# A change to a kernel

A Trainium2 kernel in Tile for eight cores. Each change is traced through the code before it is run; then its result is given, and at the end why.

## The inputs

From the reference program:

~~~python
kernel_name = 'mk_adj_resnorm_d2_adj_r2_ea862b'
~~~

The reference program's inputs, by name, type and shape, before any split over the cores:

~~~text
x: bfloat16 [4096, 256]
adj: bfloat16 [4096, 4096]
L0_gnn_W1: bfloat16 [256, 256]
L0_gnn_b1: bfloat16 [256]
L0_gnn_asrc1: bfloat16 [256]
L0_gnn_adst1: bfloat16 [256]
L0_gnn_W2: bfloat16 [256, 256]
L0_gnn_b2: bfloat16 [256]
L0_gnn_asrc2: bfloat16 [256]
L0_gnn_adst2: bfloat16 [256]
L1_gnn_wq0: bfloat16 [256, 256]
L1_gnn_bq0: bfloat16 [256]
L1_gnn_wk0: bfloat16 [256, 256]
L1_gnn_bk0: bfloat16 [256]
L1_gnn_wv0: bfloat16 [256, 256]
L1_gnn_bv0: bfloat16 [256]
L1_gnn_wres: bfloat16 [256, 256]
L1_gnn_bres: bfloat16 [256]
L1_gnn_wq1: bfloat16 [256, 256]
L1_gnn_bq1: bfloat16 [256]
L1_gnn_wk1: bfloat16 [256, 256]
L1_gnn_bk1: bfloat16 [256]
L1_gnn_wv1: bfloat16 [256, 256]
L1_gnn_bv1: bfloat16 [256]
~~~

## The kernel

This version passes the check below.

~~~python
from contextlib import ExitStack
import concourse.bass as bass
import concourse.tile as tile
from concourse import mybir
BF = mybir.dt.bfloat16
F32 = mybir.dt.float32
ALU = mybir.AluOpType
ACTF = mybir.ActivationFunctionType
AX = mybir.AxisListType
GROUPS = [list(range(8))]
SAFE = 30.0
XW = 272
def input_shard_spec():
    return {"adj": (("core_a", "core_b", "hbm"), None)}
def kernel(tc, ins, outs):
    with ExitStack() as es:
        _body(tc, tc.nc, ins, outs[0], es)
def _weave(fg, bg, per):
    bg = iter(bg)
    for _ in fg:
        for _ in range(per):
            f = next(bg, None)
            if f is not None:
                f()
    for f in bg:
        f()
def _body(tc, nc, ins, out, es):
    V, S, G, T = nc.vector, nc.scalar, nc.gpsimd, nc.tensor
    keep = es.enter_context(tc.sbuf_pool(name="keep", bufs=1))
    work = es.enter_context(tc.sbuf_pool(name="work", bufs=2))
    ps_big = es.enter_context(tc.psum_pool(name="ps_big", bufs=2))
    ps_tp = es.enter_context(tc.psum_pool(name="ps_tp", bufs=2))
    ps_mi = es.enter_context(tc.psum_pool(name="ps_mi", bufs=2))
    def K(shape, dt, name):
        return keep.tile(shape, dt, name=name)
    def tp_tile():
        return ps_tp.tile([128, 1024], BF, name="tp")
    def mi_tile():
        return ps_mi.tile([128, 512], F32, name="mi")
    def big_tile():
        return ps_big.tile([128, 1024], F32, name="big")
    adjT = K([128, 4, 8, 512], BF, "adjT")
    h1a = [K([128, 8, XW], BF, f"h1a{r}") for r in range(4)]
    ssa = K([128, 8, 8], F32, "ssa")
    ident = K([128, 128], BF, "ident")
    ones = K([128, 128], BF, "ones")
    xown = K([128, 4, XW], BF, "xown")
    x1f = K([128, 4, 256], F32, "x1f")
    h1s = K([128, 4, XW], BF, "h1s")
    x1s = K([128, 4, XW], BF, "x1s")
    x1Ts = K([128, 4, 2, 128], BF, "x1Ts")
    epsc = K([128, 4], F32, "epsc")
    V.memset(epsc[:], -0.5)
    pid = nc.sync.partition_id()
    G.memset(ident[:], 0.0)
    G.affine_select(out=ident[:], in_=ident[:], compare_op=ALU.not_equal, fill=1.0, base=0,
                    pattern=[[-1, 128]], channel_multiplier=1)
    G.memset(ones[:], 1.0)
    g_mask = ExitStack()
    gat = g_mask.enter_context(tc.sbuf_pool(name="gat", bufs=1))
    g_x = ExitStack()
    gx = g_x.enter_context(tc.sbuf_pool(name="gx", bufs=1))
    g_st = ExitStack()
    early = g_st.enter_context(tc.sbuf_pool(name="early", bufs=1, side="right"))
    stage = g_st.enter_context(tc.sbuf_pool(name="stage", bufs=3, side="right"))
    defer1 = g_st.enter_context(tc.sbuf_pool(name="defer1", bufs=16, side="right"))
    mask = gat.tile([128, 4, 8, 512], BF, name="mask")
    xall = gx.tile([128, 8, 4, XW], BF, name="xall")
    def load_w(name, pool=keep):
        t = pool.tile([128, 2, 256], BF, name="w_" + name)
        nc.sync.dma_start(out=t[:], in_=ins[name].rearrange("(c p) d -> p c d", p=128))
        return t
    def load_row(name):
        t = K([128, 256], BF, "r_" + name)
        G.memset(t[:], 0.0)
        nc.sync.dma_start(out=t[0:1, :], in_=ins[name][:].unsqueeze(0))
        return t
    def load_bc(name):
        t = early.tile([128, 256], BF, name="bc_" + name)
        nc.sync.dma_start(out=t[:], in_=ins[name][:].partition_broadcast(128))
        return t
    def load_col(name):
        t = K([128, 2], BF, "c_" + name)
        nc.sync.dma_start(out=t[:], in_=ins[name].rearrange("(c p) -> p c", p=128), allow_slow_non_contiguous=True)
        return t
    nc.sync.dma_start(out=xown[:, :, 0:256],
                      in_=ins["x"][bass.ds(pid * 512, 512), :].rearrange("(r p) d -> p r d", p=128))
    G.memset(xown[:, :, 256:XW], 1.0)
    W1 = load_w("L0_gnn_W1")
    a1s, a1d = load_bc("L0_gnn_asrc1"), load_bc("L0_gnn_adst1")
    G.memset(xall[:, :, :, 256:257], 1.0)
    stages = []
    W = {}
    for R in range(8):
        st = stage.tile([128, 4, 512], BF, name="st")
        nc.sync.dma_start(out=st[:], in_=ins["adj"].rearrange("(r p) j -> p r j", p=128)[:, :, R * 512:(R + 1) * 512])
        nc.sync.dma_start(out=xall[:, R, :, 0:256],
                          in_=ins["x"][R * 512:(R + 1) * 512, :].rearrange("(r p) d -> p r d", p=128))
        stages.append(st)
        if R == 0:
            adiag = early.tile([128, 4, 128], BF, name="adiag")
            for r in range(4):
                nc.sync.dma_start(out=adiag[:, r, :],
                                  in_=ins["adj"][r * 128:(r + 1) * 128, bass.ds(pid * 512 + r * 128, 128)])
        if R == 1:
            W2 = load_w("L0_gnn_W2")
            a2s, a2d = load_bc("L0_gnn_asrc2"), load_bc("L0_gnn_adst2")
            b1r, b1c, b2r = load_row("L0_gnn_b1"), load_col("L0_gnn_b1"), load_row("L0_gnn_b2")
        if R == 3:
            wq = [load_w(f"L1_gnn_wq{i}", early) for i in range(2)]
            wk = [load_w(f"L1_gnn_wk{i}", early) for i in range(2)]
            bqc = [load_col(f"L1_gnn_bq{i}") for i in range(2)]
        if R == 4:
            wv = [load_w(f"L1_gnn_wv{i}", early) for i in range(2)]
            wres = load_w("L1_gnn_wres", early)
            bvr = [load_row(f"L1_gnn_bv{i}") for i in range(2)]
            bresr = load_row("L1_gnn_bres")
    def score_vectors(Wm, a_s, a_d, tag):
        wc = K([128, 2, 2], F32, "wc" + tag)
        for c in range(2):
            for k, a in enumerate((a_s, a_d)):
                junk = work.tile([128, 256], F32, name="y4", bufs=4)
                V.scalar_tensor_tensor(out=junk[:], in0=Wm[:, c, :], scalar=1.0, in1=a[:], op0=ALU.mult,
                                       op1=ALU.mult, accum_out=wc[:, c, k:k + 1])
        hi = K([128, 2, 2], BF, "whi" + tag)
        lo = K([128, 2, 2], BF, "wlo" + tag)
        V.tensor_copy(out=hi[:], in_=wc[:])
        V.tensor_tensor(out=lo[:], in0=wc[:], in1=hi[:], op=ALU.subtract)
        rep = K([128, 2, 2, 128], BF, "wrep" + tag)
        for k, t in enumerate((hi, lo)):
            for c in range(2):
                V.tensor_scalar(out=rep[:, k, c, :], in0=ones[:], scalar1=t[:, c, 1:2], scalar2=None, op0=ALU.mult)
        return hi, lo, rep
    def score_cols(hi, lo, xTc, dst):
        ps = mi_tile()
        n = 0
        for c in range(2):
            for t in (hi, lo):
                T.matmul(ps[:, 0:2], xTc(c), t[:, c, :], start=(n == 0), stop=(n == 3))
                n += 1
        V.tensor_copy(out=dst, in_=ps[:, 0:2])
    def tpose(src):
        tp = tp_tile()
        for c in range(2):
            T.transpose(tp[:, c * 128:(c + 1) * 128], src[:, c * 128:(c + 1) * 128], ident[:])
        return tp[:, 0:256].rearrange("p (c r) -> p c r", c=2)
    def ecopy(eng, out, in_):
        if eng is S:
            S.copy(out=out, in_=in_)
        else:
            eng.tensor_copy(out=out, in_=in_)
    def gather(cc, sem, dst, src):
        inc = cc.remote_dma_broadcast_einops(dst, src, remote_sem=sem, repeat="R p f -> S p R f")
        cc.wait_inc(sem, inc, acquire=[dst])
    def flatT(t):
        return t.rearrange("p c i -> p (c i)")
    cc_stack = ExitStack()
    cc = cc_stack.enter_context(tc.collective(
        replica_groups=GROUPS, sems=5, shared_outs=[ssa[:]] + [t[:] for t in h1a]))
    sems = list(cc.sems)
    hi1, lo1, rep1 = score_vectors(W1, a1s, a1d, "1")
    xoT = early.tile([128, 4, 2, 128], BF, name="xoT")
    for r in range(4):
        ecopy(S, xoT[:, r], tpose(xown[:, r, :]))
    sc1 = K([128, 4, 2], F32, "sc1")
    for r in range(4):
        score_cols(hi1, lo1, lambda c: xoT[:, r, c, :], sc1[:, r, :])
    ss_send = K([128, 8], F32, "ss_send")
    V.memset(ss_send[:], 0.0)
    V.tensor_copy(out=ss_send[:, 0:4], in_=sc1[:, :, 0])
    V.tensor_copy(out=ss_send[:, 4:8], in_=sc1[:, :, 1])
    gather(cc, sems[0], ssa[:], ss_send[:])
    adj0 = K([128, 4], F32, "adj0")
    for r in range(4):
        junk = work.tile([128, 256], F32, name="y4", bufs=4)
        V.scalar_tensor_tensor(out=junk[:, 0:128], in0=adiag[:, r, :], scalar=1.0, in1=ident[:], op0=ALU.mult,
                               op1=ALU.mult, accum_out=adj0[:, r:r + 1])
    V.tensor_scalar(out=adj0[:], in0=adj0[:], scalar1=0.0, scalar2=None, op0=ALU.is_equal)
    def gat_factors(sc, xT4, rep, tag):
        ps = mi_tile()
        n = 0
        for c in range(2):
            for k in range(2):
                T.matmul(ps[:], rep[:, k, c, :], xT4[:, :, c, :], start=(n == 0), stop=(n == 3))
                n += 1
        Gt = gat.tile([128, 512], BF, name="G" + tag)
        S.activation(out=Gt[:], in_=ps[:], func=ACTF.Exp, scale=0.8)
        ug = K([128, 3, 4], F32, "ug" + tag)
        S.activation(out=ug[:, 0, :], in_=sc[:, :, 0], func=ACTF.Exp)
        S.activation(out=ug[:, 1, :], in_=sc[:, :, 0], func=ACTF.Exp, scale=0.2)
        S.activation(out=ug[:, 2, :], in_=sc[:, :, 1], func=ACTF.Exp, scale=0.8)
        V.tensor_tensor(out=ug[:, 0, :], in0=ug[:, 0, :], in1=ug[:, 2, :], op=ALU.mult)
        V.tensor_tensor(out=ug[:, 0, :], in0=ug[:, 0, :], in1=ug[:, 1, :], op=ALU.max)
        V.tensor_tensor(out=ug[:, 0, :], in0=ug[:, 0, :], in1=adj0[:], op=ALU.mult)
        Dg = gat.tile([128, 4, 128], BF, name="Dg" + tag)
        for r in range(4):
            V.tensor_scalar(out=Dg[:, r, :], in0=ident[:], scalar1=ug[:, 0, r:r + 1], scalar2=None, op0=ALU.mult)
        return Gt, Dg
    def guard(maxes, tag):
        m = K([128, 1], F32, "gm" + tag)
        V.tensor_reduce(out=m[:], in_=maxes, axis=AX.X, op=ALU.max)
        ok = K([128, 1], BF, "gok" + tag)
        V.tensor_scalar(out=ok[:], in0=m[:], scalar1=SAFE, scalar2=None, op0=ALU.is_le)
        ps = mi_tile()
        T.matmul(ps[:, 0:1], ones[:], ok[:], start=True, stop=True)
        bad = K([128, 1], mybir.dt.int32, "gbad" + tag)
        V.tensor_scalar(out=bad[:], in0=ps[:, 0:1], scalar1=127.5, scalar2=None, op0=ALU.is_lt)
        return nc.values_load(bad[0:1, 0:1], min_val=0, max_val=1)
    def true_max_gat(Z, sc, hl, x_own, x_of, lateP):
        a = work.tile([128, 512], F32, name="slow_a", bufs=1)
        sd = work.tile([128, 3, 4], F32, name="slow_s", bufs=1)
        nm = work.tile([128, 3, 4], F32, name="slow_m", bufs=1)
        V.tensor_copy(out=sd[:, 0, :], in_=sc[:, :, 1])
        V.tensor_scalar(out=sd[:, 1, :], in0=sc[:, :, 1], scalar1=0.2, scalar2=None, op0=ALU.mult)
        V.tensor_tensor(out=sd[:, 2, :], in0=sc[:, :, 0], in1=sc[:, :, 1], op=ALU.add)
        V.scalar_tensor_tensor(out=sd[:, 2, :], in0=sd[:, 2, :], scalar=0.2, in1=sd[:, 2, :], op0=ALU.mult, op1=ALU.max)
        V.tensor_scalar(out=nm[:, 0, :], in0=sd[:, 2, :], scalar1=-1.0, scalar2=None, op0=ALU.mult)
        def steps(use):
            with tc.For_i(0, 8) as R:
                bc = mi_tile()
                for r in range(4):
                    for q in range(2):
                        dg = work.tile([128, 128], BF, name="slow_d", bufs=2)
                        V.tensor_scalar(out=dg[:], in0=ident[:], scalar1=hl[q][:, r, bass.ds(R, 1)], scalar2=None,
                                        op0=ALU.mult)
                        T.matmul(bc[:, r * 128:(r + 1) * 128], ones[:], dg[:], start=(q == 0), stop=(q == 1))
                for rt in range(4):
                    S.activation(out=a[:], in_=bc[:], func=ACTF.Identity, bias=sd[:, 1, rt:rt + 1], scale=0.2)
                    V.scalar_tensor_tensor(out=a[:], in0=bc[:], scalar=sd[:, 0, rt:rt + 1], in1=a[:], op0=ALU.add,
                                           op1=ALU.max)
                    tp = tp_tile()
                    for r in range(4):
                        m = work.tile([128, 128], BF, name="slow_d", bufs=2)
                        V.tensor_copy(out=m[:], in_=mask[:, r, bass.ds(R, 1), rt * 128:(rt + 1) * 128]
                                      .rearrange("p a i -> p (a i)"))
                        T.transpose(tp[:, r * 128:(r + 1) * 128], m[:], ident[:])
                    pen = work.tile([128, 512], BF, name="E", bufs=3)
                    V.tensor_scalar(out=pen[:], in0=tp[:, 0:512], scalar1=-1.0, scalar2=1e30, op0=ALU.add, op1=ALU.mult)
                    V.tensor_tensor(out=a[:], in0=a[:], in1=pen[:], op=ALU.add)
                    use(R, rt)
        def row_max(R, rt):
            V.tensor_reduce(out=nm[:, 1, rt:rt + 1], in_=a[:], axis=AX.X, op=ALU.max, negate=True)
            V.tensor_tensor(out=nm[:, 0, rt:rt + 1], in0=nm[:, 0, rt:rt + 1], in1=nm[:, 1, rt:rt + 1], op=ALU.min)
        steps(row_max)
        V.tensor_tensor(out=nm[:, 2, :], in0=sd[:, 2, :], in1=nm[:, 0, :], op=ALU.add)
        S.activation(out=nm[:, 2, :], in_=nm[:, 2, :], func=ACTF.Exp)
        V.tensor_tensor(out=nm[:, 2, :], in0=nm[:, 2, :], in1=adj0[:], op=ALU.mult)
        for P in lateP:
            V.memset(P[:], 0.0)
        for rt in range(4):
            Zr = Z[rt // 2][:, rt % 2, 0:257]
            if rt >= 2:
                T.matmul(Zr, ident[:], x_own[:, rt, 0:257], start=False, stop=True)
            dg = work.tile([128, 128], BF, name="slow_d", bufs=2)
            V.tensor_scalar(out=dg[:], in0=ident[:], scalar1=nm[:, 2, rt:rt + 1], scalar2=None, op0=ALU.mult)
            T.matmul(Zr, dg[:], x_own[:, rt, 0:257], start=True, stop=False)
        def add_keys(R, rt):
            P = work.tile([128, 512], BF, name="E", bufs=3)
            S.activation(out=P[:], in_=a[:], func=ACTF.Exp, bias=nm[:, 0, rt:rt + 1], scale=1.0)
            tp = tp_tile()
            for r in range(4):
                T.transpose(tp[:, r * 128:(r + 1) * 128], P[:, r * 128:(r + 1) * 128], ident[:])
            PT = work.tile([128, 8, 128], BF, name="PT", bufs=3)
            V.tensor_copy(out=PT[:, 0:4, :], in_=tp[:, 0:512].rearrange("p (k i) -> p k i", k=4))
            for r in range(4):
                T.matmul(Z[rt // 2][:, rt % 2, 0:257], PT[:, r, :], x_of(r, R), start=False, stop=False)
        steps(add_keys)
        for rt in range(2):
            T.matmul(Z[0][:, rt, 0:257], lateP[0][:, 0:128], x_own[:, rt, 0:257], start=False, stop=True)
    def edge_tile(n, Gt, u, v, r, R, pool, bufs=None):
        E = work.tile([128, 512], BF, name="E", bufs=3)
        V.tensor_scalar(out=E[:], in0=Gt[:], scalar1=u, scalar2=v, op0=ALU.mult, op1=ALU.max)
        P = pool.tile([128, 512], BF, name="Pm", **({} if bufs is None else dict(bufs=bufs)))
        eng = G if n % 5 in (1, 3) else V
        eng.tensor_tensor(out=P[:], in0=E[:], in1=mask[:, r, R, :], op=ALU.mult)
        return P
    def edge_mm(Z, P, rts, x, stop):
        for rt in rts:
            T.matmul(Z[rt // 2][:, rt % 2, 0:257], P[:, rt * 128:(rt + 1) * 128], x, start=False, stop=stop)
    G1, Dg1 = gat_factors(sc1, xoT, rep1, "1")
    uv1 = K([128, 2, 8, 4], F32, "uv1")
    S.activation(out=uv1[:, 0], in_=ssa[:, :, 0:4], func=ACTF.Exp)
    S.activation(out=uv1[:, 1], in_=ssa[:, :, 0:4], func=ACTF.Exp, scale=0.2)
    def z_start(Dg, xo):
        Z = [big_tile().rearrange("p (a b) -> p a b", a=2) for _ in range(2)]
        for r in range(4):
            T.matmul(Z[r // 2][:, r % 2, 0:257], Dg[:, r, :], xo[:, r, 0:257], start=True, stop=False)
        return Z
    Z = z_start(Dg1, xown)
    late, lateP = [], []
    gmx1 = K([128, 1], F32, "gmx1")
    V.tensor_reduce(out=gmx1[:], in_=ssa[:], axis=AX.XY, op=ALU.max, apply_absolute_value=True)
    bad1 = guard(gmx1[:], "1")
    def adj_block(R, rr):
        tp = tp_tile().rearrange("p (a i) -> p a i", a=2)
        for k in range(2):
            r = rr * 2 + k
            for rt in range(4):
                T.transpose(tp[:, k, rt * 128:(rt + 1) * 128], stages[R][:, rt, r * 128:(r + 1) * 128], ident[:])
        S.copy(out=adjT[:, rr * 2:rr * 2 + 2, R, :], in_=tp)
        V.tensor_scalar(out=mask[:, rr * 2:rr * 2 + 2, R, :], in0=adjT[:, rr * 2:rr * 2 + 2, R, :], scalar1=0.0,
                        scalar2=None, op0=ALU.not_equal)
    adj_block(0, 0)
    for n in range(32):
        R, r = n // 4, n % 4
        if n % 2 == 0 and n < 30:
            adj_block((n + 2) // 4, (n + 2) % 4 // 2)
        P = edge_tile(n, G1, uv1[:, 0, R, r:r + 1], uv1[:, 1, R, r:r + 1], r, R, defer1)
        x = xall[:, R, r, 0:257]
        if n < 16:
            edge_mm(Z, P, range(4), x, False)
        else:
            edge_mm(Z, P, (0, 1), x, n == 31)
            lateP.append(P)
            late.append(lambda P=P, x=x, n=n: edge_mm(Z, P, (2, 3), x, n == 31))
    def split_scores(src):
        hb = work.tile([128, 8], BF, name="slow_b", bufs=1)
        hl = [work.tile([128, 4, 8], F32, name=f"slow_h{q}", bufs=1) for q in range(2)]
        for r in range(4):
            V.tensor_copy(out=hb[:], in_=src(r))
            V.tensor_copy(out=hl[0][:, r, :], in_=hb[:])
            V.tensor_tensor(out=hl[1][:, r, :], in0=src(r), in1=hl[0][:, r, :], op=ALU.subtract)
        return hl
    with tc.If(bad1):
        true_max_gat(Z, sc1, split_scores(lambda r: ssa[:, :, r]), xown,
                     lambda r, R: xall[:, bass.ds(R, 1), r, 0:257].rearrange("p a d -> p (a d)"), lateP)
    hi2, lo2, rep2 = score_vectors(W2, a2s, a2d, "2")
    def gat_out(Zs, rts, ZTs):
        Zns = []
        for r in rts:
            Zr = Zs[r // 2][:, r % 2, :]
            rl = work.tile([128, 1], F32, name="rl", bufs=4)
            V.reciprocal(out=rl[:], in_=Zr[:, 256:257])
            Zn = work.tile([128, 256], BF, name="Zn4", bufs=4)
            S.activation(out=Zn[:], in_=Zr[:, 0:256], func=ACTF.Copy, scale=rl[:])
            Zns.append(Zn)
        yield
        for Zn in Zns:
            ZT = work.tile([128, 2, 128], BF, name="ZT4", bufs=4)
            ecopy(V, ZT[:], tpose(Zn))
            ZTs.append(ZT)
        yield
    sc2 = K([128, 4, 2], F32, "sc2")
    h1T = K([128, 4, 2, 128], BF, "h1T")
    b1cf = K([128, 2], F32, "b1cf")
    V.tensor_copy(out=b1cf[:], in_=b1c[:])
    G.memset(h1s[:, :, 256:XW], 1.0)
    def epilogue1(rts):
        ZTs = []
        yield from gat_out(Z, rts, ZTs)
        for r, ZT in zip(rts, ZTs):
            ps2 = mi_tile()
            for o in range(2):
                for c in range(2):
                    T.matmul(ps2[:, o * 128:(o + 1) * 128], W1[:, c, o * 128:(o + 1) * 128], ZT[:, c, :],
                             start=(c == 0), stop=(c == 1))
                S.activation(out=h1T[:, r, o, :], in_=ps2[:, o * 128:(o + 1) * 128], func=ACTF.Relu,
                             bias=b1cf[:, o:o + 1])
            yield
        for r, ZT in zip(rts, ZTs):
            ps = mi_tile()
            T.matmul(ps[:, 0:256], ones[:], b1r[:], start=True, stop=False)
            for c in range(2):
                T.matmul(ps[:, 0:256], ZT[:, c, :], W1[:, c, :], start=False, stop=(c == 1))
            V.tensor_scalar(out=h1s[:, r, 0:256], in0=ps[:, 0:256], scalar1=0.0, scalar2=None, op0=ALU.max)
            yield
        for r in rts:
            score_cols(hi2, lo2, lambda c: h1T[:, r, c, :], sc2[:, r, :])
            V.tensor_copy(out=h1s[:, r, 258:259], in_=sc2[:, r, 0:1])
            V.tensor_tensor(out=h1s[:, r, 259:260], in0=sc2[:, r, 0:1], in1=h1s[:, r, 258:259], op=ALU.subtract)
            gather(cc, sems[1 + r], h1a[r][:], h1s[:, r, :])
            yield
    _weave(epilogue1((0, 1)), late, 2)
    A, qb, wvT, bvb = [], [], [], []
    def transposed_w(w, name):
        t = K([128, 2, 256], BF, name)
        tp = tp_tile()
        for ci in range(2):
            for co in range(2):
                T.transpose(tp[:, (ci * 2 + co) * 128:(ci * 2 + co + 1) * 128], w[:, co, ci * 128:(ci + 1) * 128], ident[:])
        S.copy(out=t[:], in_=tp[:, 0:512].rearrange("p (c o) -> p c o", c=2))
        return t
    def prep():
        for i in range(2):
            At = K([128, 2, 256], BF, f"A{i}")
            for c in range(2):
                ps = mi_tile()
                for o in range(2):
                    T.matmul(ps[:, 0:256], wq[i][:, o, c * 128:(c + 1) * 128], wk[i][:, o, :], start=(o == 0),
                             stop=(o == 1))
                S.mul(out=At[:, c, :], in_=ps[:, 0:256], mul=1.0 / 16.0)
            A.append(At)
            q = K([128, 2], F32, f"qb{i}")
            for c in range(2):
                ps = mi_tile()
                for o in range(2):
                    T.matmul(ps[:, 0:1], wk[i][:, o, c * 128:(c + 1) * 128], bqc[i][:, o:o + 1], start=(o == 0),
                             stop=(o == 1))
                S.mul(out=q[:, c:c + 1], in_=ps[:, 0:1], mul=1.0 / 16.0)
            qb.append(q)
            b = K([128, 256], F32, f"bvb{i}")
            ps = mi_tile()
            T.matmul(ps[:, 0:256], ones[:], bvr[i][:], start=True, stop=True)
            S.copy(out=b[:], in_=ps[:, 0:256])
            bvb.append(b)
            wvT.append(transposed_w(wv[i], f"wvT{i}"))
    for _ in epilogue1((2, 3)):
        pass
    prep()
    wresT = transposed_w(wres, "wresT")
    cc_stack.close()
    g_st.close()
    g_x.close()
    x1p = es.enter_context(tc.sbuf_pool(name="x1p", bufs=1, side="right", reuse_waits="tile"))
    x1a = [x1p.tile([128, 8, XW], BF, name=f"x1a{r}") for r in range(4)]
    x1Ta = [x1p.tile([128, 8, 2, 128], BF, name=f"x1Ta{r}") for r in range(4)]
    cc = cc_stack.enter_context(tc.collective(
        replica_groups=GROUPS, sems=8, shared_outs=[t[:] for t in x1a + x1Ta]))
    sems = list(cc.sems)
    g_d2 = ExitStack()
    defer2 = g_d2.enter_context(tc.sbuf_pool(name="defer2", bufs=16, reuse_waits="tile"))
    G2, Dg2 = gat_factors(sc2, h1T, rep2, "2")
    uv2 = K([128, 2, 4, 8], F32, "uv2")
    Z2 = z_start(Dg2, h1s)
    late2, lateP2 = [], []
    gmx2 = K([128, 5], F32, "gmx2")
    V.tensor_reduce(out=gmx2[:, 4:5], in_=sc2[:, :, 1], axis=AX.X, op=ALU.max, apply_absolute_value=True)
    for r in range(4):
        sv = work.tile([128, 8], F32, name="sv")
        V.tensor_tensor(out=sv[:], in0=h1a[r][:, :, 258], in1=h1a[r][:, :, 259], op=ALU.add)
        V.tensor_reduce(out=gmx2[:, r:r + 1], in_=sv[:], axis=AX.X, op=ALU.max, apply_absolute_value=True)
        if r == 3:
            bad2 = guard(gmx2[:], "2")
        S.activation(out=uv2[:, 0, r, :], in_=sv[:], func=ACTF.Exp)
        S.activation(out=uv2[:, 1, r, :], in_=sv[:], func=ACTF.Exp, scale=0.2)
        for R in range(8):
            n = r * 8 + R
            P = edge_tile(n, G2, uv2[:, 0, r, R:R + 1], uv2[:, 1, r, R:R + 1], r, R, defer2)
            x = h1a[r][:, R, 0:257]
            if n < 16:
                edge_mm(Z2, P, range(4), x, False)
            else:
                edge_mm(Z2, P, (0, 1), x, n == 31)
                lateP2.append(P)
                late2.append(lambda P=P, x=x, n=n: edge_mm(Z2, P, (2, 3), x, n == 31))
    with tc.If(bad2):
        hl2 = [work.tile([128, 4, 8], F32, name=f"slow_h{q}", bufs=1) for q in range(2)]
        for r in range(4):
            for q in range(2):
                V.tensor_copy(out=hl2[q][:, r, :], in_=h1a[r][:, :, 258 + q])
        true_max_gat(Z2, sc2, hl2, h1s,
                     lambda r, R: h1a[r][:, bass.ds(R, 1), 0:257].rearrange("p a d -> p (a d)"), lateP2)
    def rstd(rs, mv, n):
        V.tensor_scalar(out=rs[:, 0, 0:n], in0=mv, scalar1=1e-5, scalar2=None, op0=ALU.add)
        G.tensor_tensor(out=rs[:, 1, 0:n], in0=rs[:, 0, 0:n], in1=epsc[:, 0:n], op=ALU.pow)
    def make_q(i, xTr, q):
        ps = mi_tile()
        for o in range(2):
            for c in range(2):
                T.matmul(ps[:, o * 128:(o + 1) * 128], A[i][:, c, o * 128:(o + 1) * 128], xTr[:, c, :],
                         start=(c == 0), stop=(c == 1))
            V.tensor_scalar(out=q[:, o, :], in0=ps[:, o * 128:(o + 1) * 128], scalar1=qb[i][:, o:o + 1],
                            scalar2=None, op0=ALU.add)
    qT0 = K([128, 4, 2, 128], BF, "qT0")
    res = K([128, 4, 256], F32, "res")
    G.memset(x1s[:, :, 256:XW], 1.0)
    def epilogue2(rts):
        ZTs = []
        yield from gat_out(Z2, rts, ZTs)
        ys = []
        mv = work.tile([128, 4, 2], F32, name="bmv")
        for k, (r, ZT) in enumerate(zip(rts, ZTs)):
            ps = mi_tile()
            T.matmul(ps[:, 0:256], ones[:], b2r[:], start=True, stop=False)
            for c in range(2):
                T.matmul(ps[:, 0:256], ZT[:, c, :], W2[:, c, :], start=False, stop=(c == 1))
            y = work.tile([128, 256], F32, name="y4", bufs=4)
            V.scalar_tensor_tensor(out=y[:], in0=ps[:, 0:256], scalar=0.0, in1=xown[:, r, 0:256], op0=ALU.max, op1=ALU.add)
            ys.append(y)
            yield
        for k, y in enumerate(ys):
            st = work.tile([128, 6], F32, name="bst", bufs=4)
            V.bn_stats(out=st[:], in_=y[:])
            V.bn_aggr(out=mv[:, k, :], in_=st[:])
        rs = work.tile([128, 2, 4], F32, name="brs")
        rstd(rs, mv[:, 0:len(rts), 1], len(rts))
        yield
        for k, r in enumerate(rts):
            V.tensor_scalar(out=x1f[:, r, :], in0=ys[k][:], scalar1=mv[:, k, 0:1], scalar2=rs[:, 1, k:k + 1],
                            op0=ALU.subtract, op1=ALU.mult)
            S.copy(out=x1s[:, r, 0:256], in_=x1f[:, r, :])
            yield
        for r in rts:
            ecopy(V, x1Ts[:, r], tpose(x1s[:, r, :]))
            gather(cc, sems[r], x1Ta[r].rearrange("p R c i -> p R (c i)"), flatT(x1Ts[:, r]))
            yield
        for r in rts:
            make_q(0, x1Ts[:, r], qT0[:, r])
            yield
        for r in rts:
            gather(cc, sems[4 + r], x1a[r][:], x1s[:, r, :])
            ps = mi_tile()
            T.matmul(ps[:, 0:256], ones[:], bresr[:], start=True, stop=False)
            for c in range(2):
                T.matmul(ps[:, 0:256], x1Ts[:, r, c, :], wresT[:, c, :], start=False, stop=(c == 1))
            S.copy(out=res[:, r, :], in_=ps[:, 0:256])
            yield
    _weave(epilogue2((0, 1)), late2, 1)
    fin2 = epilogue2((2, 3))
    for _ in fin2:
        pass
    cc_stack.close()
    g_d2.close()
    g_mask.close()
    att = es.enter_context(tc.sbuf_pool(name="att", bufs=1, reuse_waits="tile"))
    x2a = h1a
    x2Ta = [att.tile([128, 8, 2, 128], BF, name=f"x2Ta{r}") for r in range(4)]
    x2s = att.tile([128, 4, XW], BF, name="x2s")
    x2f = att.tile([128, 4, 256], F32, name="x2f")
    x2Ts = att.tile([128, 4, 2, 128], BF, name="x2Ts")
    qT1 = att.tile([128, 4, 2, 128], BF, name="qT1")
    outs_s = att.tile([128, 4, 256], BF, name="outs_s")
    G.memset(x2s[:, :, 256:XW], 1.0)
    cc = cc_stack.enter_context(tc.collective(
        replica_groups=GROUPS, sems=8, shared_outs=[t[:] for t in x2a + x2Ta]))
    sems = list(cc.sems)
    LAYERS = ((qT0, x1Ta, x1a), (qT1, x2Ta, x2a))
    Ps, stats, Zps = {}, {}, {}
    def scores(i, rt, r):
        qT, xT, _ = LAYERS[i]
        if (i, rt) not in Ps:
            Ps[i, rt] = att.tile([128, 4, 1024], BF, name="P", bufs=4)
            stats[i, rt] = work.tile([128, 2, 4], F32, name="stat", bufs=4)
        P, st = Ps[i, rt], stats[i, rt]
        ps = big_tile()
        for h in range(2):
            for c in range(2):
                T.matmul(ps[:, h * 512:(h + 1) * 512], qT[:, rt, c, :], xT[r][:, h * 4:(h + 1) * 4, c, :],
                         start=(c == 0), stop=(c == 1))
        V.tensor_reduce(out=st[:, 0, r:r + 1], in_=ps[:], axis=AX.X, op=ALU.max, negate=True)
        S.activation(out=P[:, r, :], in_=ps[:], func=ACTF.Exp, bias=st[:, 0, r:r + 1], scale=1.0,
                     accum_out=st[:, 1, r:r + 1])
    def normalise(i, rt):
        P, st = Ps[i, rt], stats[i, rt]
        nm = work.tile([128, 8], F32, name="nm", bufs=4)
        V.tensor_reduce(out=nm[:, 0:1], in_=st[:, 0, :], axis=AX.X, op=ALU.min)
        S.activation(out=nm[:, 1:5], in_=st[:, 0, :], func=ACTF.Exp, bias=nm[:, 0:1], scale=-1.0)
        junk = work.tile([128, 4], F32, name="junk4")
        V.scalar_tensor_tensor(out=junk[:], in0=nm[:, 1:5], scalar=1.0, in1=st[:, 1, :], op0=ALU.mult, op1=ALU.mult,
                               accum_out=nm[:, 5:6])
        V.reciprocal(out=nm[:, 6:7], in_=nm[:, 5:6])
        f = work.tile([128, 4], F32, name="fac", bufs=4)
        V.tensor_scalar(out=f[:], in0=nm[:, 1:5], scalar1=nm[:, 6:7], scalar2=None, op0=ALU.mult)
        for r in range(4):
            if r == 0:
                V.tensor_scalar(out=P[:, r, :], in0=P[:, r, :], scalar1=f[:, r:r + 1], scalar2=None, op0=ALU.mult)
            else:
                G.tensor_scalar(out=P[:, r, :], in0=P[:, r, :], scalar1=f[:, r:r + 1], scalar2=1.0, op0=ALU.mult,
                                op1=ALU.mult)
    PTs = {}
    def turn(i, rt, r):
        tp = tp_tile()
        for R in range(8):
            T.transpose(tp[:, R * 128:(R + 1) * 128], Ps[i, rt][:, r, R * 128:(R + 1) * 128], ident[:])
        PT = work.tile([128, 8, 128], BF, name="PT", bufs=3)
        V.tensor_tensor(out=PT[:], in0=tp.rearrange("p (R i) -> p R i", R=8),
                        in1=adjT[:, r, :, rt * 128:(rt + 1) * 128], op=ALU.add)
        PTs[i, rt, r] = PT
    def mix(i, rt, r):
        xa = LAYERS[i][2]
        if r == 0:
            Zps[i, rt] = mi_tile()
        PT = PTs.pop((i, rt, r))
        for R in range(8):
            T.matmul(Zps[i, rt][:, 0:257], PT[:, R, :], xa[r][:, R, 0:257], start=(r == 0 and R == 0),
                     stop=(r == 3 and R == 7))
    def finish(i, rt):
        Zp = Zps.pop((i, rt))
        Zn = work.tile([128, 256], BF, name="Zn4", bufs=4)
        S.copy(out=Zn[:], in_=Zp[:, 0:256])
        cnt = work.tile([128, 1], F32, name="cnt")
        V.tensor_copy(out=cnt[:], in_=Zp[:, 256:257])
        yield
        ZT = work.tile([128, 2, 128], BF, name="ZT4", bufs=4)
        ecopy(S, ZT[:], tpose(Zn))
        yield
        ps = mi_tile()
        for c in range(2):
            T.matmul(ps[:, 0:256], ZT[:, c, :], wvT[i][:, c, :], start=(c == 0), stop=(c == 1))
        y = work.tile([128, 256], F32, name="y4", bufs=4)
        V.scalar_tensor_tensor(out=y[:], in0=bvb[i][:], scalar=cnt[:], in1=ps[:, 0:256], op0=ALU.mult, op1=ALU.add)
        if i == 0:
            V.scalar_tensor_tensor(out=x2f[:, rt, :], in0=y[:], scalar=0.0, in1=res[:, rt, :], op0=ALU.max, op1=ALU.add)
            S.copy(out=x2s[:, rt, 0:256], in_=x2f[:, rt, :])
            yield
            ecopy(S, x2Ts[:, rt], tpose(x2s[:, rt, :]))
            gather(cc, sems[rt], x2Ta[rt].rearrange("p R c i -> p R (c i)"), flatT(x2Ts[:, rt]))
            gather(cc, sems[4 + rt], x2a[rt][:], x2s[:, rt, :])
            yield
            make_q(1, x2Ts[:, rt], qT1[:, rt])
            V.tensor_tensor(out=x2f[:, rt, :], in0=x2f[:, rt, :], in1=x1f[:, rt, :], op=ALU.add)
            yield
        else:
            x3 = work.tile([128, 256], F32, name="y4", bufs=4)
            V.scalar_tensor_tensor(out=x3[:], in0=y[:], scalar=0.0, in1=x2f[:, rt, :], op0=ALU.max, op1=ALU.add)
            st = work.tile([128, 6], F32, name="bst", bufs=4)
            mv = work.tile([128, 2], F32, name="bmv1")
            V.bn_stats(out=st[:], in_=x3[:])
            V.bn_aggr(out=mv[:], in_=st[:])
            rs = work.tile([128, 2, 4], F32, name="brs")
            rstd(rs, mv[:, 1:2], 1)
            V.tensor_scalar(out=outs_s[:, rt, :], in0=x3[:], scalar1=mv[:, 0:1], scalar2=rs[:, 1, 0:1],
                            op0=ALU.subtract, op1=ALU.mult)
            yield
            inc = cc.remote_dma_broadcast_einops(x1a[rt][:, :, 0:256], outs_s[:, rt, :], remote_sem=sems[rt],
                                                 repeat="R p f -> S p R f")
            cc.wait_inc(sems[rt], inc, acquire=[x1a[rt][:]])
            nc.sync.dma_start(out=out.rearrange("(R r p) d -> r p R d", r=4, p=128)[rt], in_=x1a[rt][:, :, 0:256])
            yield
    for i in range(2):
        if i == 1:
            cc_stack.close()
            cc = cc_stack.enter_context(tc.collective(
                replica_groups=GROUPS, sems=4, shared_outs=[t[:] for t in x1a]))
            sems = list(cc.sems)
        if i == 0:
            order = [(0, 0), (0, 1), (1, 0), (1, 1), (0, 2), (1, 2), (0, 3), (1, 3)]
        else:
            order = [(0, 0), (0, 1), (0, 2), (1, 0), (1, 1), (1, 2), (2, 0), (2, 1), (2, 2), (0, 3), (1, 3), (2, 3)]
        order += [(rt, r) for rt in range(4) for r in range(4) if (rt, r) not in order]
        done = 0
        first = 8 if i == 0 else 10
        def emit_s():
            nonlocal done
            if done < 16:
                rt, r = order[done]
                scores(i, rt, r)
                done += 1
                if all((rt, q) in order[:done] for q in range(4)):
                    normalise(i, rt)
        for _ in range(first):
            emit_s()
        fins = []
        def step():
            if fins and next(fins[0], 0) == 0:
                fins.pop(0)
        for u in range(17):
            emit_s()
            if u < 16:
                turn(i, u // 4, u % 4)
                step()
            if u > 0:
                mix(i, (u - 1) // 4, (u - 1) % 4)
                if u % 4 == 0:
                    fins.append(finish(i, u // 4 - 1))
                step()
        while fins:
            step()
    cc_stack.close()
~~~

## The check

Each version is built for the chip and then run in the instruction-level simulator with its race detector on. The run must end, and the outputs must be finite and agree with the reference within bounds. A version can fail by a data race, a semaphore race, a deadlock, NaN or inf, wrong values, a read of memory that it has not written, or a refusal by the build. The simulator fills memory that was never written with NaN and refuses most reads of bytes that still belong to an earlier tile. Tile gives a tile its slot at its first write; tiles of one tag take their slots in the order in which the code first writes them, while other ready work may be reordered; a deadlock over slots is found when the kernel is built.

## Change 1, to the kernel above

~~~diff
--- before.py
+++ after.py
@@ -41,10 +41,10 @@
         return ps_big.tile([128, 1024], F32, name="big")
     adjT = K([128, 4, 8, 512], BF, "adjT")
     h1a = [K([128, 8, XW], BF, f"h1a{r}") for r in range(4)]
-    ssa = K([128, 8, 8], F32, "ssa")
     ident = K([128, 128], BF, "ident")
     ones = K([128, 128], BF, "ones")
-    xown = K([128, 4, XW], BF, "xown")
+    xown = K([128, 4, 256], BF, "xown")
+    h0s = K([128, 4, XW], BF, "h0s")
     x1f = K([128, 4, 256], F32, "x1f")
     h1s = K([128, 4, XW], BF, "h1s")
     x1s = K([128, 4, XW], BF, "x1s")
@@ -65,7 +65,7 @@
     stage = g_st.enter_context(tc.sbuf_pool(name="stage", bufs=3, side="right"))
     defer1 = g_st.enter_context(tc.sbuf_pool(name="defer1", bufs=16, side="right"))
     mask = gat.tile([128, 4, 8, 512], BF, name="mask")
-    xall = gx.tile([128, 8, 4, XW], BF, name="xall")
+    h0a = [gx.tile([128, 8, XW], BF, name=f"h0a{r}") for r in range(4)]
     def load_w(name, pool=keep):
         t = pool.tile([128, 2, 256], BF, name="w_" + name)
         nc.sync.dma_start(out=t[:], in_=ins[name].rearrange("(c p) d -> p c d", p=128))
@@ -79,66 +79,66 @@
         t = early.tile([128, 256], BF, name="bc_" + name)
         nc.sync.dma_start(out=t[:], in_=ins[name][:].partition_broadcast(128))
         return t
+    def load_wx(name):
+        t = early.tile([128, 2, 258], BF, name="wx_" + name)
+        nc.sync.dma_start(out=t[:, :, 0:256], in_=ins[name].rearrange("(c p) d -> p c d", p=128))
+        return t
     def load_col(name):
         t = K([128, 2], BF, "c_" + name)
         nc.sync.dma_start(out=t[:], in_=ins[name].rearrange("(c p) -> p c", p=128), allow_slow_non_contiguous=True)
         return t
-    nc.sync.dma_start(out=xown[:, :, 0:256],
-                      in_=ins["x"][bass.ds(pid * 512, 512), :].rearrange("(r p) d -> p r d", p=128))
-    G.memset(xown[:, :, 256:XW], 1.0)
-    W1 = load_w("L0_gnn_W1")
-    a1s, a1d = load_bc("L0_gnn_asrc1"), load_bc("L0_gnn_adst1")
-    G.memset(xall[:, :, :, 256:257], 1.0)
+    nc.sync.dma_start(out=xown[:], in_=ins["x"][bass.ds(pid * 512, 512), :].rearrange("(r p) d -> p r d", p=128))
+    W1 = load_wx("L0_gnn_W1")
+    a1s, a1d, b1b = load_bc("L0_gnn_asrc1"), load_bc("L0_gnn_adst1"), load_bc("L0_gnn_b1")
     stages = []
-    W = {}
     for R in range(8):
         st = stage.tile([128, 4, 512], BF, name="st")
         nc.sync.dma_start(out=st[:], in_=ins["adj"].rearrange("(r p) j -> p r j", p=128)[:, :, R * 512:(R + 1) * 512])
-        nc.sync.dma_start(out=xall[:, R, :, 0:256],
-                          in_=ins["x"][R * 512:(R + 1) * 512, :].rearrange("(r p) d -> p r d", p=128))
         stages.append(st)
         if R == 0:
             adiag = early.tile([128, 4, 128], BF, name="adiag")
             for r in range(4):
                 nc.sync.dma_start(out=adiag[:, r, :],
                                   in_=ins["adj"][r * 128:(r + 1) * 128, bass.ds(pid * 512 + r * 128, 128)])
-        if R == 1:
-            W2 = load_w("L0_gnn_W2")
-            a2s, a2d = load_bc("L0_gnn_asrc2"), load_bc("L0_gnn_adst2")
-            b1r, b1c, b2r = load_row("L0_gnn_b1"), load_col("L0_gnn_b1"), load_row("L0_gnn_b2")
-        if R == 3:
-            wq = [load_w(f"L1_gnn_wq{i}", early) for i in range(2)]
-            wk = [load_w(f"L1_gnn_wk{i}", early) for i in range(2)]
-            bqc = [load_col(f"L1_gnn_bq{i}") for i in range(2)]
-        if R == 4:
-            wv = [load_w(f"L1_gnn_wv{i}", early) for i in range(2)]
-            wres = load_w("L1_gnn_wres", early)
-            bvr = [load_row(f"L1_gnn_bv{i}") for i in range(2)]
-            bresr = load_row("L1_gnn_bres")
+    W2 = load_wx("L0_gnn_W2")
+    a2s, a2d, b2b = load_bc("L0_gnn_asrc2"), load_bc("L0_gnn_adst2"), load_bc("L0_gnn_b2")
+    wq = [load_w(f"L1_gnn_wq{i}", early) for i in range(2)]
+    wk = [load_w(f"L1_gnn_wk{i}", early) for i in range(2)]
+    bqc = [load_col(f"L1_gnn_bq{i}") for i in range(2)]
+    wv = [load_w(f"L1_gnn_wv{i}", early) for i in range(2)]
+    wres = load_w("L1_gnn_wres", early)
+    bvr = [load_row(f"L1_gnn_bv{i}") for i in range(2)]
+    bresr = load_row("L1_gnn_bres")
     def score_vectors(Wm, a_s, a_d, tag):
         wc = K([128, 2, 2], F32, "wc" + tag)
         for c in range(2):
             for k, a in enumerate((a_s, a_d)):
                 junk = work.tile([128, 256], F32, name="y4", bufs=4)
-                V.scalar_tensor_tensor(out=junk[:], in0=Wm[:, c, :], scalar=1.0, in1=a[:], op0=ALU.mult,
+                V.scalar_tensor_tensor(out=junk[:], in0=Wm[:, c, 0:256], scalar=1.0, in1=a[:], op0=ALU.mult,
                                        op1=ALU.mult, accum_out=wc[:, c, k:k + 1])
-        hi = K([128, 2, 2], BF, "whi" + tag)
+        wh = K([128, 2, 2], F32, "wh" + tag)
+        wl = K([128, 2, 2], F32, "wl" + tag)
         lo = K([128, 2, 2], BF, "wlo" + tag)
-        V.tensor_copy(out=hi[:], in_=wc[:])
-        V.tensor_tensor(out=lo[:], in0=wc[:], in1=hi[:], op=ALU.subtract)
+        V.tensor_copy(out=Wm[:, :, 256:258], in_=wc[:])
+        V.tensor_tensor(out=lo[:], in0=wc[:], in1=Wm[:, :, 256:258], op=ALU.subtract)
+        V.tensor_copy(out=wh[:], in_=Wm[:, :, 256:258])
+        V.tensor_copy(out=wl[:], in_=lo[:])
         rep = K([128, 2, 2, 128], BF, "wrep" + tag)
-        for k, t in enumerate((hi, lo)):
+        for k in range(2):
             for c in range(2):
-                V.tensor_scalar(out=rep[:, k, c, :], in0=ones[:], scalar1=t[:, c, 1:2], scalar2=None, op0=ALU.mult)
-        return hi, lo, rep
-    def score_cols(hi, lo, xTc, dst):
+                V.tensor_scalar(out=rep[:, k, c, :], in0=ones[:], scalar1=(wh if k == 0 else wl)[:, c, 1:2],
+                                scalar2=None, op0=ALU.mult)
+        return lo, rep
+    def linear(Wm, lo, bb, xT, hs):
         ps = mi_tile()
-        n = 0
         for c in range(2):
-            for t in (hi, lo):
-                T.matmul(ps[:, 0:2], xTc(c), t[:, c, :], start=(n == 0), stop=(n == 3))
-                n += 1
-        V.tensor_copy(out=dst, in_=ps[:, 0:2])
+            T.matmul(ps[:, 0:258], xT[:, c, :], Wm[:, c, :], start=(c == 0), stop=False)
+        for c in range(2):
+            T.matmul(ps[:, 256:258], xT[:, c, :], lo[:, c, :], start=False, stop=(c == 1))
+        V.tensor_tensor(out=hs[:, 0:256], in0=ps[:, 0:256], in1=bb[:], op=ALU.add)
+        V.tensor_copy(out=scores_of(hs), in_=ps[:, 256:258])
+    def scores_of(rows):
+        return rows[..., 258:262].bitcast(F32)
     def tpose(src):
         tp = tp_tile()
         for c in range(2):
@@ -150,33 +150,31 @@
         else:
             eng.tensor_copy(out=out, in_=in_)
     def gather(cc, sem, dst, src):
-        inc = cc.remote_dma_broadcast_einops(dst, src, remote_sem=sem, repeat="R p f -> S p R f")
+        i32 = mybir.dt.int32
+        inc = cc.remote_dma_broadcast_einops(dst.bitcast(i32), src.bitcast(i32), remote_sem=sem,
+                                             repeat="R p f -> S p R f")
         cc.wait_inc(sem, inc, acquire=[dst])
     def flatT(t):
         return t.rearrange("p c i -> p (c i)")
     cc_stack = ExitStack()
     cc = cc_stack.enter_context(tc.collective(
-        replica_groups=GROUPS, sems=5, shared_outs=[ssa[:]] + [t[:] for t in h1a]))
+        replica_groups=GROUPS, sems=8, shared_outs=[t[:] for t in h0a + h1a]))
     sems = list(cc.sems)
-    hi1, lo1, rep1 = score_vectors(W1, a1s, a1d, "1")
+    lo1, rep1 = score_vectors(W1, a1s, a1d, "1")
+    G.memset(h0s[:, :, 256:XW], 1.0)
     xoT = early.tile([128, 4, 2, 128], BF, name="xoT")
     for r in range(4):
-        ecopy(S, xoT[:, r], tpose(xown[:, r, :]))
-    sc1 = K([128, 4, 2], F32, "sc1")
+        ecopy(S if r % 2 else V, xoT[:, r], tpose(xown[:, r, :]))
     for r in range(4):
-        score_cols(hi1, lo1, lambda c: xoT[:, r, c, :], sc1[:, r, :])
-    ss_send = K([128, 8], F32, "ss_send")
-    V.memset(ss_send[:], 0.0)
-    V.tensor_copy(out=ss_send[:, 0:4], in_=sc1[:, :, 0])
-    V.tensor_copy(out=ss_send[:, 4:8], in_=sc1[:, :, 1])
-    gather(cc, sems[0], ssa[:], ss_send[:])
+        linear(W1, lo1, b1b, xoT[:, r], h0s[:, r, :])
+        gather(cc, sems[r], h0a[r][:], h0s[:, r, :])
     adj0 = K([128, 4], F32, "adj0")
     for r in range(4):
         junk = work.tile([128, 256], F32, name="y4", bufs=4)
         V.scalar_tensor_tensor(out=junk[:, 0:128], in0=adiag[:, r, :], scalar=1.0, in1=ident[:], op0=ALU.mult,
                                op1=ALU.mult, accum_out=adj0[:, r:r + 1])
     V.tensor_scalar(out=adj0[:], in0=adj0[:], scalar1=0.0, scalar2=None, op0=ALU.is_equal)
-    def gat_factors(sc, xT4, rep, tag):
+    def gat_g(xT4, rep, tag):
         ps = mi_tile()
         n = 0
         for c in range(2):
@@ -185,6 +183,8 @@
                 n += 1
         Gt = gat.tile([128, 512], BF, name="G" + tag)
         S.activation(out=Gt[:], in_=ps[:], func=ACTF.Exp, scale=0.8)
+        return Gt
+    def gat_diag(sc, tag):
         ug = K([128, 3, 4], F32, "ug" + tag)
         S.activation(out=ug[:, 0, :], in_=sc[:, :, 0], func=ACTF.Exp)
         S.activation(out=ug[:, 1, :], in_=sc[:, :, 0], func=ACTF.Exp, scale=0.2)
@@ -195,7 +195,12 @@
         Dg = gat.tile([128, 4, 128], BF, name="Dg" + tag)
         for r in range(4):
             V.tensor_scalar(out=Dg[:, r, :], in0=ident[:], scalar1=ug[:, 0, r:r + 1], scalar2=None, op0=ALU.mult)
-        return Gt, Dg
+        return Dg
+    def key_factors(uv, gmx, ha, r):
+        s = scores_of(ha[r])
+        S.activation(out=uv[:, 0, r, :], in_=s[:, :, 0], func=ACTF.Exp)
+        S.activation(out=uv[:, 1, r, :], in_=s[:, :, 0], func=ACTF.Exp, scale=0.2)
+        V.tensor_reduce(out=gmx[:, r:r + 1], in_=s, axis=AX.XY, op=ALU.max, apply_absolute_value=True)
     def guard(maxes, tag):
         m = K([128, 1], F32, "gm" + tag)
         V.tensor_reduce(out=m[:], in_=maxes, axis=AX.X, op=ALU.max)
@@ -277,19 +282,20 @@
     def edge_mm(Z, P, rts, x, stop):
         for rt in rts:
             T.matmul(Z[rt // 2][:, rt % 2, 0:257], P[:, rt * 128:(rt + 1) * 128], x, start=False, stop=stop)
-    G1, Dg1 = gat_factors(sc1, xoT, rep1, "1")
-    uv1 = K([128, 2, 8, 4], F32, "uv1")
-    S.activation(out=uv1[:, 0], in_=ssa[:, :, 0:4], func=ACTF.Exp)
-    S.activation(out=uv1[:, 1], in_=ssa[:, :, 0:4], func=ACTF.Exp, scale=0.2)
+    sc1, sc2 = scores_of(h0s), scores_of(h1s)
+    G1 = gat_g(xoT, rep1, "1")
+    Dg1 = gat_diag(sc1, "1")
+    uv1 = K([128, 2, 4, 8], F32, "uv1")
+    gmx1 = K([128, 4], F32, "gmx1")
+    for r in range(4):
+        key_factors(uv1, gmx1, h0a, r)
     def z_start(Dg, xo):
         Z = [big_tile().rearrange("p (a b) -> p a b", a=2) for _ in range(2)]
         for r in range(4):
             T.matmul(Z[r // 2][:, r % 2, 0:257], Dg[:, r, :], xo[:, r, 0:257], start=True, stop=False)
         return Z
-    Z = z_start(Dg1, xown)
+    Z = z_start(Dg1, h0s)
     late, lateP = [], []
-    gmx1 = K([128, 1], F32, "gmx1")
-    V.tensor_reduce(out=gmx1[:], in_=ssa[:], axis=AX.XY, op=ALU.max, apply_absolute_value=True)
     bad1 = guard(gmx1[:], "1")
     def adj_block(R, rr):
         tp = tp_tile().rearrange("p (a i) -> p a i", a=2)
@@ -305,8 +311,8 @@
         R, r = n // 4, n % 4
         if n % 2 == 0 and n < 30:
             adj_block((n + 2) // 4, (n + 2) % 4 // 2)
-        P = edge_tile(n, G1, uv1[:, 0, R, r:r + 1], uv1[:, 1, R, r:r + 1], r, R, defer1)
-        x = xall[:, R, r, 0:257]
+        P = edge_tile(n, G1, uv1[:, 0, r, R:R + 1], uv1[:, 1, r, R:R + 1], r, R, defer1)
+        x = h0a[r][:, R, 0:257]
         if n < 16:
             edge_mm(Z, P, range(4), x, False)
         else:
@@ -322,53 +328,27 @@
             V.tensor_tensor(out=hl[1][:, r, :], in0=src(r), in1=hl[0][:, r, :], op=ALU.subtract)
         return hl
     with tc.If(bad1):
-        true_max_gat(Z, sc1, split_scores(lambda r: ssa[:, :, r]), xown,
-                     lambda r, R: xall[:, bass.ds(R, 1), r, 0:257].rearrange("p a d -> p (a d)"), lateP)
-    hi2, lo2, rep2 = score_vectors(W2, a2s, a2d, "2")
-    def gat_out(Zs, rts, ZTs):
-        Zns = []
+        true_max_gat(Z, sc1, split_scores(lambda r: scores_of(h0a[r])[:, :, 0]), h0s,
+                     lambda r, R: h0a[r][:, bass.ds(R, 1), 0:257].rearrange("p a d -> p (a d)"), lateP)
+    lo2, rep2 = score_vectors(W2, a2s, a2d, "2")
+    h1T = K([128, 4, 2, 128], BF, "h1T")
+    G.memset(h1s[:, :, 256:XW], 1.0)
+    def epilogue1(rts):
+        hs = []
         for r in rts:
-            Zr = Zs[r // 2][:, r % 2, :]
+            Zr = Z[r // 2][:, r % 2, :]
             rl = work.tile([128, 1], F32, name="rl", bufs=4)
             V.reciprocal(out=rl[:], in_=Zr[:, 256:257])
-            Zn = work.tile([128, 256], BF, name="Zn4", bufs=4)
-            S.activation(out=Zn[:], in_=Zr[:, 0:256], func=ACTF.Copy, scale=rl[:])
-            Zns.append(Zn)
+            h = work.tile([128, 256], BF, name="Zn4", bufs=4)
+            S.activation(out=h[:], in_=Zr[:, 0:256], func=ACTF.Relu, scale=rl[:])
+            hs.append(h)
         yield
-        for Zn in Zns:
-            ZT = work.tile([128, 2, 128], BF, name="ZT4", bufs=4)
-            ecopy(V, ZT[:], tpose(Zn))
-            ZTs.append(ZT)
+        for r, h in zip(rts, hs):
+            ecopy(V, h1T[:, r], tpose(h))
         yield
-    sc2 = K([128, 4, 2], F32, "sc2")
-    h1T = K([128, 4, 2, 128], BF, "h1T")
-    b1cf = K([128, 2], F32, "b1cf")
-    V.tensor_copy(out=b1cf[:], in_=b1c[:])
-    G.memset(h1s[:, :, 256:XW], 1.0)
-    def epilogue1(rts):
-        ZTs = []
-        yield from gat_out(Z, rts, ZTs)
-        for r, ZT in zip(rts, ZTs):
-            ps2 = mi_tile()
-            for o in range(2):
-                for c in range(2):
-                    T.matmul(ps2[:, o * 128:(o + 1) * 128], W1[:, c, o * 128:(o + 1) * 128], ZT[:, c, :],
-                             start=(c == 0), stop=(c == 1))
-                S.activation(out=h1T[:, r, o, :], in_=ps2[:, o * 128:(o + 1) * 128], func=ACTF.Relu,
-                             bias=b1cf[:, o:o + 1])
-            yield
-        for r, ZT in zip(rts, ZTs):
-            ps = mi_tile()
-            T.matmul(ps[:, 0:256], ones[:], b1r[:], start=True, stop=False)
-            for c in range(2):
-                T.matmul(ps[:, 0:256], ZT[:, c, :], W1[:, c, :], start=False, stop=(c == 1))
-            V.tensor_scalar(out=h1s[:, r, 0:256], in0=ps[:, 0:256], scalar1=0.0, scalar2=None, op0=ALU.max)
-            yield
         for r in rts:
-            score_cols(hi2, lo2, lambda c: h1T[:, r, c, :], sc2[:, r, :])
-            V.tensor_copy(out=h1s[:, r, 258:259], in_=sc2[:, r, 0:1])
-            V.tensor_tensor(out=h1s[:, r, 259:260], in0=sc2[:, r, 0:1], in1=h1s[:, r, 258:259], op=ALU.subtract)
-            gather(cc, sems[1 + r], h1a[r][:], h1s[:, r, :])
+            linear(W2, lo2, b2b, h1T[:, r], h1s[:, r, :])
+            gather(cc, sems[4 + r], h1a[r][:], h1s[:, r, :])
             yield
     _weave(epilogue1((0, 1)), late, 2)
     A, qb, wvT, bvb = [], [], [], []
@@ -419,20 +399,16 @@
     sems = list(cc.sems)
     g_d2 = ExitStack()
     defer2 = g_d2.enter_context(tc.sbuf_pool(name="defer2", bufs=16, reuse_waits="tile"))
-    G2, Dg2 = gat_factors(sc2, h1T, rep2, "2")
+    G2 = gat_g(h1T, rep2, "2")
+    Dg2 = gat_diag(sc2, "2")
     uv2 = K([128, 2, 4, 8], F32, "uv2")
     Z2 = z_start(Dg2, h1s)
     late2, lateP2 = [], []
-    gmx2 = K([128, 5], F32, "gmx2")
-    V.tensor_reduce(out=gmx2[:, 4:5], in_=sc2[:, :, 1], axis=AX.X, op=ALU.max, apply_absolute_value=True)
+    gmx2 = K([128, 4], F32, "gmx2")
     for r in range(4):
-        sv = work.tile([128, 8], F32, name="sv")
-        V.tensor_tensor(out=sv[:], in0=h1a[r][:, :, 258], in1=h1a[r][:, :, 259], op=ALU.add)
-        V.tensor_reduce(out=gmx2[:, r:r + 1], in_=sv[:], axis=AX.X, op=ALU.max, apply_absolute_value=True)
+        key_factors(uv2, gmx2, h1a, r)
         if r == 3:
             bad2 = guard(gmx2[:], "2")
-        S.activation(out=uv2[:, 0, r, :], in_=sv[:], func=ACTF.Exp)
-        S.activation(out=uv2[:, 1, r, :], in_=sv[:], func=ACTF.Exp, scale=0.2)
         for R in range(8):
             n = r * 8 + R
             P = edge_tile(n, G2, uv2[:, 0, r, R:R + 1], uv2[:, 1, r, R:R + 1], r, R, defer2)
@@ -444,11 +420,7 @@
                 lateP2.append(P)
                 late2.append(lambda P=P, x=x, n=n: edge_mm(Z2, P, (2, 3), x, n == 31))
     with tc.If(bad2):
-        hl2 = [work.tile([128, 4, 8], F32, name=f"slow_h{q}", bufs=1) for q in range(2)]
-        for r in range(4):
-            for q in range(2):
-                V.tensor_copy(out=hl2[q][:, r, :], in_=h1a[r][:, :, 258 + q])
-        true_max_gat(Z2, sc2, hl2, h1s,
+        true_max_gat(Z2, sc2, split_scores(lambda r: scores_of(h1a[r])[:, :, 0]), h1s,
                      lambda r, R: h1a[r][:, bass.ds(R, 1), 0:257].rearrange("p a d -> p (a d)"), lateP2)
     def rstd(rs, mv, n):
         V.tensor_scalar(out=rs[:, 0, 0:n], in0=mv, scalar1=1e-5, scalar2=None, op0=ALU.add)
@@ -465,19 +437,18 @@
     res = K([128, 4, 256], F32, "res")
     G.memset(x1s[:, :, 256:XW], 1.0)
     def epilogue2(rts):
-        ZTs = []
-        yield from gat_out(Z2, rts, ZTs)
         ys = []
         mv = work.tile([128, 4, 2], F32, name="bmv")
-        for k, (r, ZT) in enumerate(zip(rts, ZTs)):
-            ps = mi_tile()
-            T.matmul(ps[:, 0:256], ones[:], b2r[:], start=True, stop=False)
-            for c in range(2):
-                T.matmul(ps[:, 0:256], ZT[:, c, :], W2[:, c, :], start=False, stop=(c == 1))
+        for r in rts:
+            Zr = Z2[r // 2][:, r % 2, :]
+            rl = work.tile([128, 1], F32, name="rl", bufs=4)
+            V.reciprocal(out=rl[:], in_=Zr[:, 256:257])
             y = work.tile([128, 256], F32, name="y4", bufs=4)
-            V.scalar_tensor_tensor(out=y[:], in0=ps[:, 0:256], scalar=0.0, in1=xown[:, r, 0:256], op0=ALU.max, op1=ALU.add)
+            S.activation(out=y[:], in_=Zr[:, 0:256], func=ACTF.Relu, scale=rl[:])
             ys.append(y)
-            yield
+        yield
+        for r, y in zip(rts, ys):
+            V.tensor_tensor(out=y[:], in0=y[:], in1=xown[:, r, :], op=ALU.add)
         for k, y in enumerate(ys):
             st = work.tile([128, 6], F32, name="bst", bufs=4)
             V.bn_stats(out=st[:], in_=y[:])
~~~

### Trace

1. The diff in order.
- `ssa` goes; `xown` narrows to `[128,4,256]`; `h0s` `[128,4,272]` is added.
- `xall` becomes four `h0a{r}` `[128,8,272]` in `gx`.
- `load_wx` puts W1/W2 in `early` as `[128,2,258]`; `b1b`, `b2b` are new rows there. The weight loads other than W1 move behind the eight stage loads.
- `score_vectors` writes columns 256:258 of the weight tile; `linear` replaces `score_cols`; `scores_of` views columns 258:262 as fp32.
- `gather` bitcasts to int32; the first collective takes 8 sems and shares `h0a + h1a`.
- `gat_factors` splits into `gat_g` and `gat_diag`; `key_factors` is new.
- The edge loop indexes `uv1[:, 0, r, R:R+1]` and `h0a[r][:, R, 0:257]`.
- Both slow paths use `split_scores`; `gat_out` goes; both epilogues drop their projections.

2. Space. `h0a` takes 4·8·272·2 = 17408 B, which is exactly `xall`'s size. `early` gains 2·1032 + 2·512 = 3088 B. `keep` gains `h0s` 2176 and loses W1/W2 2048, rows 1024, `ssa` 256 and `xown` 128. Net growth is near 2 KB. First-phase large tiles: keep about 84352, work 19968, gat 36864, gx 17408, early 15376, stage 12288, defer1 16384, together 202640 B. Small tiles add about 3 KB, against about 208 KiB usable by the Trainium skill's SBUF page. More than 5 KiB remains.

3. Algebra. Previously, relu(ZT·W1 + b1) was formed after normalising. Now `h0s = x·W1 + b1` is aggregated and divided by column 256. The weights over column 256 sum to the denominator, so the bias passes through unchanged. The diagonal term uses `z_start(Dg1, h0s)`, so own rows carry the same bias and the same 1.0. Is bias leaking into the scores? Columns 256:258 of the weight tile hold W·a only, and `V.tensor_tensor(out=hs[:, 0:256], ..., in1=bb[:])` touches only 0:256. Scores stay bias-free, as before.

4. PSUM in `linear`. Matmul 1: `ps[:, 0:258]`, start=True, 1032 B, one bank. Matmul 2 adds over 258 columns. Matmuls 3 and 4 add `lo` into 256:258 with start=False. Bits there were set by matmul 1, so they add. Does it matter that 0:256 never receives stop? The PSUM page states that `last_mm` behaves as flag 0, so on the chip the data stand. Could VectorE read 0:256 while TensorE still writes 256:258 of that bank? Tile serialises two engines on one bank of a tensor, so the read follows matmul 4. The final result for 256:258 is x·(hi+lo), as `score_cols` gave.

5. The fp32 view. Column 258 is byte 516 in a 544 B row; both divide by 4. `h0s` gives `[128,4,2]`, `h0a[r]` gives `[128,8,2]`, one row gives `[128,2]`. Does the memset overwrite the scores? `G.memset(h0s[:, :, 256:XW], 1.0)` precedes the loop that calls `linear`, and `G.memset(h1s...)` precedes `epilogue1`. The write-after-write pair is ordered in that direction. Column 256 stays 1.0. A half of an fp32 score can look like a bf16 NaN, but matmuls read 0:257 and the slow path too, so no reader sees it as bf16.

6. Gather. `dst.bitcast(i32)` is `[128,8,136]`, source `[128,136]`; bytes are unchanged, and row offsets r·272 are even. The flattened transposes go from 256 to 128 columns. The source's 272 columns are all written: 256 by bias add, the tail by memset. Semaphores: `sems[r]` takes 0..3, `sems[4 + r]` takes 4..7; each gets one gather and one `wait_inc(sem, inc, acquire=[dst])`. No semaphore has two uses in that collective.

7. Lifetime. `h0a` lives in `gx`; `cc_stack.close()` precedes `g_x.close()`. The late closures read it inside `_weave(epilogue1((0, 1)), late, 2)`. That generator now yields 1+1+2 = 4 times, so 8 of 16 closures run inside; `for f in bg` runs the other 8 before `epilogue1((2, 3))`. Z[1] is therefore complete when rows 2,3 are read, and Z[0] closed at n = 31 in the main loop. `defer2` may land on `h0a` bytes, but every remote write was waited for and the reads are tile-tracked. W2 and `b2b` in `early` are last read in `epilogue1`, before `g_st.close()`.

8. Load order. Stage has 3 slots; the R=3 load needs `adj_block` of R=0. Can W2 behind stage 7 close a cycle? `adj_block` needs stages, `ident`, `tp` slots and nothing from W2 or wq. W1 and `b1b` are issued before stage 0. W2's first compute reader, `score_vectors(W2,...)`, follows the edge loop. `guard` needs the gathered `h0a` where it formerly needed `ssa`; `h0a` depends on W1, `b1b`, `xown`, all ahead of stage 0. No cycle appears; the queue that issues remote DMAs is not printed.

9. Edge loop. n=0: R=0,r=0, `uv1[:,0,0,0:1]`, `h0a[0][:,0,...]`. n=18: R=4,r=2, `uv1[:,0,2,4:5]`. n=31: R=7,r=3, `uv1[:,0,3,7:8]`. `key_factors` fills `uv[:, 0, r, :]` with eight R values, matching. Slots: 16 `Pm` early ones are released before the 16 retained ones, since their matmuls run at once.

10. Guard and slow path. The XY reduction of `[128,8,2]` covers both score kinds for all rows, and `gmx` has four columns all written before `guard`. `split_scores` gives `[128,8]` fp32 sources, and `slow_b`/`slow_h` are bufs=1, released between uses.

11. Epilogues. `ACTF.Relu, scale=rl[:]` scales by a positive reciprocal before relu, matching the old nonlinearity. `h1T` gets the transposed bf16 result, then `linear(W2...)` and `gat_g(h1T...)` read it. `epilogue2` adds `xown[:, r, :]`, 256 wide. `y4` holds two tiles of four. Remaining names `b1r`, `b2r`, `hi2` and `gat_out` have no reader left. Rounding of projected rows to bf16 moves before averaging, a change of ordinary bf16 size.

12. Operands. GpSimd's memsets touch only SBUF. VectorE has one PSUM input in each new op. `wh`/`wl` are fp32 pointer scalars holding the same bf16 values. The `Ellipsis` index and `bitcast` on views rest on unprinted builder code.

13. Weighing. No fault was found. The riskiest new access is the fp32 score pair in bf16 rows sent across cores; the memset-before-`linear` order and `cc.wait_inc(sem, inc, acquire=[dst])` close it. The forecast is that the version passes, with residual doubt over tolerance and views.

Verdict before the run: it passes the check (chance of passing: 80 in 100).

### Result

The version passed the check.

## Why change 1 passed

A near version produced NaN or inf:

~~~text
concourse.bass_interp.WorkerFailure: Worker process crashed during simulation: 2 (exit code 1), 7 (exit code 1), 8 (exit code 1)
Worker 2 raised bass_rust.NonfiniteError: h0s_117 has 2 nan elements, 0.005744485294117647%
(The other workers' errors are in this exception's `raised`, and on stderr.)
~~~

From that version to this one:

~~~diff
--- before.py
+++ after.py
@@ -151,5 +151,7 @@
             eng.tensor_copy(out=out, in_=in_)
     def gather(cc, sem, dst, src):
-        inc = cc.remote_dma_broadcast_einops(dst, src, remote_sem=sem, repeat="R p f -> S p R f")
+        i32 = mybir.dt.int32
+        inc = cc.remote_dma_broadcast_einops(dst.bitcast(i32), src.bitcast(i32), remote_sem=sem,
+                                             repeat="R p f -> S p R f")
         cc.wait_inc(sem, inc, acquire=[dst])
     def flatT(t):
~~~

The change stores two fp32 scores in four bf16 columns of each sent `h0s` and `h1s` row: `rows[..., 258:262].bitcast(F32)`. Read as bf16, each score is two unrelated halves, and a low half whose exponent bits are all ones is NaN or inf although the score is an ordinary number.

Compute code avoids that reading: matmuls take 0:257, and scores are read through `scores_of`. The broadcast sends the whole row. `src.bitcast(i32)` and `dst.bitcast(i32)` make it a copy of integers, so the same bytes carry no float value to test.

The near version differs only there: it passes `dst, src` in bf16. Its message reports `h0s_117` with 2 NaN elements, 0.005744485294117647%. That is 2 of 34816 = 128·272, exactly one `h0s[:, r, :]`; the whole tile has 139264 elements. The printed diff touches only the gather's views, and with them changed the version passes, so the bf16 gather source is the access that was refused. The message says only that the tile holds NaN elements; that the bf16 type of the read decides follows from the diff, since the same bytes pass as int32. The row's 544 bytes make 136 whole int32 words, and the score bytes start at 516, a multiple of 4.

Whether a chip would have copied the bf16-typed rows intact is not run.

The trace in hindsight. The forecast was right, but its reasons miss the line that decides. Step 5 raised the correct hazard, a half that "can look like a bf16 NaN", and listed matmuls and slow path without the gather; its conclusion holds only through the int32 views. Step 6 saw those views but noted only their shapes, the even row offsets and that "bytes are unchanged".

Step 13 is false: "the memset-before-`linear` order" and `cc.wait_inc(sem, inc, acquire=[dst])` "close it". The near version has both and failed; the two bitcasts close it.

The recount agrees elsewhere: 202640 B of large tiles, 3088 B growth in `early`, 4 yields with 8 closures, 136 words per row. Step 12's "one PSUM input in each new op" should read at most one: the new `V.tensor_tensor` that adds `xown[:, r, :]` to `y` reads only SBUF. Step 12 left `bitcast` and the `Ellipsis` index to unprinted builder code; the pass settles both, and step 13's tolerance doubt.

To carry over. When fp32 values are packed into a bf16 row, list every access that covers those columns, whole-row DMAs included, and check that each reads them as fp32 or as an integer type.
